# A change to a kernel

A Trainium2 kernel in raw Bass. Each change is traced through the code before it is run; then its result is given, and at the end why.

## The kernel

This version passes the check below. Parts that the changes do not touch are left out, as marked.

~~~python
from contextlib import ExitStack
import concourse.bass as bass
from concourse import mybir
F32 = mybir.dt.float32
F32R = mybir.dt.float32r
I32 = mybir.dt.int32
U32 = mybir.dt.uint32
ALU = mybir.AluOpType
ACT = mybir.ActivationFunctionType
AX = mybir.AxisListType
P = 128
BANK = 512
EPS = 1e-5
class Steps:
    def __init__(self, sem, names):
        self.sem, self.names = sem, names
    def at(self, run, name):
        return self.sem, run * len(self.names) + self.names.index(name) + 1
def rounds(background, order, steps, lanes):
    for _ in range(steps):
        for job in background[:lanes]:
            try:
                name = next(job)
            except StopIteration:
                background.remove(job)
                continue
            if name is not None:
                order.append(name)
def build(nc, x, ctx, lnm_g, lnm_b, lnl_g, lnl_b, Wq, Wkv, Wout, rw, rb, w1, w2, cq, ckv, cc, Wr, Wg, Wu, Wd, out):
    B, S, D = x.shape
    M = ctx.shape[1]
    INNER = Wq.shape[1]
    DH = 64
    H = INNER // DH
    E = rw.shape[1]
    F_B = w2.shape[1]
    F_D = Wd.shape[1]
    HC = 16
    DC = D // HC
    TPB = S // P
    NT = B * TPB
    KT = S // P
    TOPS_OF = TPB + 1
    PAIRS = H // 2
    N = B * S
    ROW = D + 2
    TILES_B = (N - E) // P + E
    TILES_D = (2 * N - E) // P + E
    KNOWN = [B - 1, 2]
    EARLY = [-(-(KNOWN[0] * S - E * (P - 1)) // P), -(-(2 * KNOWN[1] * S - E * (P - 1)) // P) - 1]
    LAG = (1, 2)
    GROUP = 4
    OTS = GROUP + 2
    ALL = B * PAIRS
    assert D == P and B * M == P and S == BANK and HC * M == BANK
    with ExitStack() as stack:
        def sb(name, *shape, dt=F32):
            return stack.enter_context(nc.sbuf_tensor(name, [P, *shape], dt))
        def sem(name):
            return stack.enter_context(nc.semaphore(name))
        X = sb("X", NT, D)
        NRM = sb("NRM", TPB, ROW)
        WC = sb("WC", 4, D)
        WKREP = WC[:, 3, :]
        CTX, CTXN, CT = (WC[:, i, :] for i in range(3))
        STATS = sb("STATS", B, TPB, 6)
        MV = sb("MV", B, TPB, 2)
        RSTD = sb("RSTD", B, TPB)
        NMR = sb("NMR", B, TPB)
        MINUS_HALF = sb("MINUS_HALF", TPB)
        IDENT = sb("IDENT", P)
        ONES = sb("ONES", P)
        GAINS = sb("GAINS", 4)
        GROWS = WC[0:4, 3, :]
        XT = sb("XT", S)
        CTH = sb("CTH", P, dt=F32R)
        CTL = sb("CTL", P, dt=F32R)
        CTRAW = sb("CTRAW", P)
        WOUT = sb("WOUT", PAIRS, D)
        KCH = sb("KCH", PAIRS, P, dt=F32R)
        KCF = sb("KCF", PAIRS, P)
        TOPS = sb("TOPS", TPB, 2, 2)
        TOPT = sb("TOPT", P + 16 * TPB)
        MINUS = sb("MINUS", P, dt=F32R)
        with ExitStack() as queries:
            QF = queries.enter_context(nc.sbuf_tensor("QF", [P, GROUP, S], F32))
            TOPROW = queries.enter_context(nc.sbuf_tensor("TOPROW", [P, GROUP, S], F32R))
        BIG = sb("BIG", 3, KT * INNER)
        V = BIG[:, 1:3, :].rearrange("p k (t n) -> p k t n", t=KT)
        VC = sb("VC", B, PAIRS // GROUP, P)
        PT = sb("PT", 4, KT, S)
        PTT = PT[:, :, :, :].rearrange("p a k n -> p (a k n)").rearrange("p (r t h n) -> p r t h n", r=2, t=KT, h=2)
        PTC = sb("PTC", 2, 2, S)
        WA = PT[:, 0:2, :, :].rearrange("p a k n -> p (a k n)")[:, 0:3 * INNER]
        PSUMS = sb("PSUMS", 2, 2, S)
        ROWS_F = sb("ROWS_F", GROUP + 1, 32)
        REC = sb("REC", S)
        RECS = sb("RECS", S, dt=F32R)
        SPREAD_F = PT[:, 2, 0, :].rearrange("p (a n) -> p a n", a=GROUP)
        MINUS_F = PT[:, 2, 1, 0:P]
        SPREAD = sb("SPREAD", GROUP, P, dt=F32R)
        OT = sb("OT", OTS, S)
        RW = sb("RW", 2, E)
        RB = sb("RB", E)
        RBT = RB[:, :].unsqueeze(1).broadcast_to([P, TPB, E])
        TIE = sb("TIE", TPB, E)
        ROUT = sb("ROUT", 2, 6, TPB, E)
        RSM = sb("RSM", 2, 8, TPB)
        FILL = sb("FILL", TPB)
        PLACE = sb("PLACE", 2, 3, TPB, E)
        SLOT = sb("SLOT", 2, 2, TPB, dt=I32)
        RUN = sb("RUN", 2, NT + 1, E)
        LOWER = sb("LOWER", P)
        JP = sb("JP", TILES_D)
        TOKEN = sb("TOKEN", NT)
        EMPTY = sb("EMPTY", ROW)
        LIN = sb("LIN", E * NT)
        INCL = sb("INCL", E, E)
        TAB = sb("TAB", 4, E)
        ROW_OF = sb("ROW_OF", TILES_D, dt=I32)
        DONE = sb("DONE", E)
        NEXT = sb("NEXT", E)
        LINB = sb("LINB", TILES_D)
        W_OF = sb("W_OF", TILES_D, dt=I32)
        IDX = sb("IDX", 8, dt=I32)
        DUMP = sb("DUMP", TILES_D)
        KREP = PT[:, 1, 0, 0:P]
        VREP = sb("VREP", B, DC)
        with ExitStack() as first:
            def sb1(name, *shape):
                return first.enter_context(nc.sbuf_tensor(name, [P, *shape], F32R))
            WH = sb1("WH", 3, INNER)
            WL = sb1("WL", 3, INNER)
            XTH = sb1("XTH", 2, S)
            XTL = sb1("XTL", 2, S)
            QH = sb1("QH", 2, S)
            QL = sb1("QL", 2, S)
            KH = sb1("KH", 2, S)
            KL = sb1("KL", 2, S)
        W2ALL = sb("W2ALL", E * F_B)
        SIL = sb("SIL", 3, BANK)
        XGT = sb("XGT", 3, P)
        XG = sb("XG", 8, ROW)
        PASSED = sb("PASSED", TILES_D, E)
        SHIFT = sb("SHIFT", TILES_D, E)
        HAS = sb("HAS", E, NT)
        TAB8 = sb("TAB8", E, E)
        LINROW = sb("LINROW", 2, TILES_D)
        WS = sb("WS", 2, 2, BANK)
        YS = sb("YS", 8, P)
        CMASK = sb("CMASK", HC)
        CMASK4 = sb("CMASK4", 4)
        CTREP = PT[:, 0, 2, :].rearrange("p (b c k) -> p b c k", b=B, c=4)
        C_BUFS = PTC[:, :, :, :].rearrange("p a b n -> p (a b n)")
        KBD = C_BUFS[:, 0:B * P].rearrange("p (b h k) -> p b h k", b=B, h=4)
        TOPC = C_BUFS[:, BANK:2 * BANK].rearrange("p (t c n) -> p t c n", t=TPB, c=4)
        TOPROWC = C_BUFS[:, 2 * BANK:3 * BANK]
        MINUSC = C_BUFS[:, 3 * BANK:3 * BANK + P]
        VBD = C_BUFS[:, 3 * BANK + P:3 * BANK + P + B * 32].rearrange("p (b n) -> p b n", b=B)
        SUMBD = C_BUFS[:, 3 * BANK + P + B * 32:3 * BANK + P + (B + 1) * 32]
        PSUM = stack.enter_context(nc.psum_tensor("PSUM", [P, 8, BANK], F32))
        W1G, W1U = BIG[:, 0, :], BIG[:, 1, :]
        WGUALL = BIG[:, 0, :]
        WDALL = BIG[:, 1, 0:E * 2 * F_D]
        INTS = [PSUMS[:, 0, i, 0:E * NT].bitcast(I32) for i in range(2)]
        TOKEN_INTS = PSUMS[:, 0, 0, E * NT:E * NT + NT].bitcast(I32)
        NORMS = [BIG[:, 2, i * TPB * ROW:(i + 1) * TPB * ROW] for i in range(2 * B - 1)]
        NORM = [NORMS[b].rearrange("p (t n) -> p t n", t=TPB) for b in range(B)]
        NORM2 = [NORMS[B + b].rearrange("p (t n) -> p t n", t=TPB) for b in range(B - 1)] + [NRM[:, :, :]]
        FEAT = [OT[:, b, :] for b in range(B)]
        QT = [NORMS[b][:, 0:S] for b in range(B)]
        OC = PSUMS[:, :, 0, :]
        def dram(name, rows, width):
            return nc.dram_tensor(name, [rows, width], F32, kind="Internal").ap()
        LIST = [dram("lists_b", E * N + TILES_B * P, ROW), dram("lists_d", E * N + TILES_D * P, ROW)]
        RES = [dram("results_b", N + TILES_B * P, D), dram("results_d", 2 * N + TILES_D * P, D)]
# ... lines 177 to 183 left out
        cleared = [sem("cleared_b"), sem("cleared_d")]
        s_sent = [[sem(f"rows_{w}{i}") for i in "01"] for w in "bd"]
        s_x = [sem(f"list_tile_{i}") for i in range(8)]
# ... lines 187 to 189 left out
        CONST = Steps(sem("consts"), ["ident0", "ident", "half", "ones", "empty0", "empty", "topt", "minus0", "rows0", "spread0",
                                      "minus1", "minus2", "rows1", "rows", "rows_c0", "rows_c1", "rows_c", "iota0", "iota2", "iota1",
                                      "spread1", "spread", "tie", "lower", "incl0", "incl", "run", "next"])
        s_lin = sem("lin")
        s_jp = sem("jp")
# ... lines 195 to 198 left out
        RUN_OF = {name: i for i, name in enumerate(runs)}
        LN = Steps(sem("ln"), ["stats", "aggr"])
        LNP = Steps(sem("ln_pool"), ["eps", "less", "rstd", "bias"])
        s_nrm = sem("normed")
        LNB = [Steps(sem(f"ln_{b}"), ["stats", "aggr"]) for b in range(B)]
        LNBP = [Steps(sem(f"ln_pool_{b}"), ["eps", "less", "rstd", "bias"]) for b in range(B)]
# ... lines 205 to 209 left out
        TURN_OF = {name: i + 1 for i, name in enumerate(turns)}
        s_tr = sem("lane_turned")
        CTD = Steps(sem("ctx_dve"), ["ct", "low", "raw"])
        s_cth = sem("ctx_high")
        XTD = Steps(sem("features_dve"), ["feat", "low"])
# ... lines 215 to 240 left out
        s_copied, s_index = sem("row_copies"), sem("row_numbers")
        TABLES = Steps(sem("tables"), ["has", "used", "mul", "shift", "incl", "incl2", "passed", "moved", "row", "row_of",
                                       "exp", "w_of"])
        EARLY_TABLES = Steps(sem("early_tables"), ["has", "used", "mul", "shift", "incl", "incl2", "passed", "moved", "row",
                                                   "row_of", "exp", "w_of", "done", "next", "base"])
        s_dump = sem("dump_rows")
        s_tx, s_xt, s_fill, s_idx = sem("list_turned"), sem("list_kept"), sem("fill"), sem("row_index")
        s_ws = sem("expert_weights_kept")
        s_gu, s_sil, s_hid = sem("gate_up"), sem("silu"), sem("hidden")
        s_dn, s_ysc = sem("down"), sem("scaled")
        CMASKS = Steps(sem("masks"), ["one", "from", "head", "topc", "minus0", "minus1", "minus2", "minus3", "minus4"])
        CD = Steps(sem("kv_dve"), ["wk", "ctrep", "krep", "vrep", "mask4"])
        CP = Steps(sem("kv_pe"), ["k", "v"])
        s_kb, s_vb = sem("kb"), sem("vb")
        s_taken = [sem("taken_b"), sem("taken_d")]
        CPP = [Steps(sem(f"c_pe{b}"), ["turn", "q", "top", "topturn", "scores", "sums", "pv", "made"]) for b in range(B)]
        CPA = [Steps(sem(f"c_act{b}"), ["feat", "q", "toprow", "exp0", "exp1"]) for b in range(B)]
        CPD = [Steps(sem(f"c_dve{b}"), ["top0", "top1", "rec", "normed"]) for b in range(B)]
        s_cadd = sem("c_added")
        TAKES_BANKS = {"values", "context_values", "qk", "top", "max_turn", "scores", "context_scores", "context_sums", "spread", "out", "a_turn", "r0_turn", "r0_logits", "r0_run"}
        ITERATION = (
# ... lines 262 to 264 left out
        def put(i, at, name, a):
            beside[i].setdefault(at, []).append((name, a))
# ... lines 267 to 322 left out
        last = 2 * B - 1
        for at in ITERATION:
# ... lines 325 to 353 left out
        SCORED = {step: i + 1 for i, step in enumerate(scored)}
        def scores_of(i):
            return SCORED["scores", (i, KT - 1)]
        def context_of(g):
            return SCORED["context_scores", g]
# ... lines 359 to 366 left out
        def rows_done(which, b):
            return s_sent[which][b % 2], 16 * TPB * (which + 1) * (b // 2 + 1)
        def over_e(v):
            return v.unsqueeze(2).broadcast_to([P, TPB, E])
        def stage(which):
            FF, tiles = (F_B, TILES_B) if which == 0 else (F_D, TILES_D)
            return FF, tiles, 0 if which == 0 else TILES_B
        def tile_banks(which, j):
            if which == 0:
                return (3 if j == 1 else 7, (2, 0)[j % 2], (6, 5)[j % 2]) if j < EARLY[0] else (6 + j % 2, (2, 0)[j % 2], 4 + j % 2)
            return (6, 5)[j] if j < 2 else (7, 5)[j % 2], j % 3, (6, 4)[j % 2]
        def fetched(g):
            return s_x[g % 8], 16 * (g // 8 + 1)
        def scattered(g):
            return s_y[g % 8], 16 * (g // 8 + 1)
        def sync_program(sp):
# ... lines 383 to 394 left out
            sp.dma_start(RB[:, :], rb.rearrange("(a e) -> a e", a=1).broadcast_to([P, E])).then_inc(ld_r, 16)
            sp.wait_ge(*CONST.at(0, "empty"))
            for which in range(2):
                view = LIST[which].rearrange("(p n) w -> p n w", p=P)
                n = LIST[which].shape[0] // P
                for i in range(4):
                    a, z = i * n // 4, (i + 1) * n // 4
                    sp.dma_start(view[:, a:z, :], EMPTY[:, :].unsqueeze(1).broadcast_to([P, z - a, ROW])).then_inc(cleared[which], 16)
            sp.wait_ge(*CTD.at(0, "raw"))
            sp.wait_ge(s_vctx, 1)
# ... lines 405 to 407 left out
            sp.wait_ge(s_pv, (B - 1) * PAIRS)
# ... lines 409 to 414 left out
            def gates_of(first, end):
                sp.dma_start(W1G.rearrange("p (e n) -> p e n", e=E)[:, first:end, :],
                             w1[first:end, :, 0:F_B].rearrange("e p n -> p e n")).then_inc(ld_w1, 16)
# ... lines 418 to 421 left out
            for which in range(2):
# ... lines 423 to 426 left out
                for j in range(n_tiles):
# ... lines 428 to 431 left out
                    if before + j >= 8:
                        sp.wait_ge(s_ysc, before + j - 7)
                    at = sp.value_load(ROW_OF[0:1, j:j + 1], min_val=0, max_val=E * N + (n_tiles - 1) * P)
                    sp.dma_start(XG[:, (before + j) % 8, :], LIST[which][bass.ds(at, P), :]).then_inc(s_x[(before + j) % 8], 16)
                for g in range(before + n_tiles - 8, before + n_tiles):
                    sp.wait_ge(*scattered(g))
                sp.wait_ge(s_kb, B)
                sp.wait_ge(s_vb, B + 1)
# ... lines 440 to 446 left out
                if which == 0:
                    sp.wait_ge(s_dn, TILES_B)
                    for i, w in enumerate((Wg, Wu)):
                        sp.dma_start(WGUALL.rearrange("p (e a n) -> p a e n", e=E, a=2)[:, i],
# ... lines 451 to 458 left out
        def pool_program(pool):
            pool.memset(IDENT[:, :], 0.0).then_inc(CONST.sem, 1)
            pool.wait_ge(*CONST.at(0, "ident0"))
            pool.affine_select(out=IDENT[:, :], in_=IDENT[:, :], compare_op=ALU.not_equal, fill=1.0, base=0,
                               pattern=[[-1, P]], channel_multiplier=1).then_inc(CONST.sem, 1)
            pool.memset(MINUS_HALF[:, :], -0.5).then_inc(CONST.sem, 1)
            pool.memset(ONES[:, :], 1.0).then_inc(CONST.sem, 1)
            pool.memset(EMPTY[:, :], 0.0).then_inc(CONST.sem, 1)
            pool.wait_ge(*CONST.at(0, "empty0"))
            pool.memset(EMPTY[:, D:D + 1], -1.0).then_inc(CONST.sem, 1)
            pool.wait_ge(*CONST.at(0, "half"))
            def constants():
                pool.memset(TOPT[:, :], 0.0).then_inc(CONST.sem, 1)
                pool.memset(MINUS_F, 0.0).then_inc(CONST.sem, 1)
                pool.memset(ROWS_F[:, :, :], 1.0).then_inc(CONST.sem, 1)
                pool.memset(SPREAD_F, 0.0).then_inc(CONST.sem, 1)
                for k in range(2):
                    pool.wait_ge(*CONST.at(0, f"minus{k}"))
                    pool.affine_select(out=MINUS_F, in_=MINUS_F, compare_op=ALU.not_equal, fill=-1.0, base=-64 * k,
                                       pattern=[[0, P]], channel_multiplier=1).then_inc(CONST.sem, 1)
                pool.wait_ge(*CONST.at(0, "rows0"))
                pool.memset(ROWS_F[:, 0:GROUP, 0:GROUP], 0.0).then_inc(CONST.sem, 1)
                pool.wait_ge(*CONST.at(0, "rows1"))
                for p in range(GROUP):
                    last = pool.memset(ROWS_F[:, p, p:p + 1], 1.0)
                last.then_inc(CONST.sem, 1)
                pool.memset(ROWS_F[:, GROUP, 0:GROUP], 1.0).then_inc(CONST.sem, 1)
                pool.wait_ge(*CONST.at(0, "rows_c0"))
                pool.affine_select(out=ROWS_F[:, GROUP, 0:GROUP], in_=ROWS_F[:, GROUP, 0:GROUP], compare_op=ALU.is_ge, fill=0.0,
                                   base=0, pattern=[[-M, GROUP]], channel_multiplier=1).then_inc(CONST.sem, 1)
                pool.wait_ge(*CONST.at(0, "rows_c1"))
                pool.affine_select(out=ROWS_F[:, GROUP, 0:GROUP], in_=ROWS_F[:, GROUP, 0:GROUP], compare_op=ALU.is_ge, fill=0.0,
                                   base=M - 1, pattern=[[M, GROUP]], channel_multiplier=-1).then_inc(CONST.sem, 1)
                pool.iota(INTS[0][:, 0:TILES_D], [[P, TILES_D]], base=0, channel_multiplier=1).then_inc(CONST.sem, 1)
                pool.iota(TOKEN_INTS, [[S, B], [1, TPB]], base=0, channel_multiplier=TPB).then_inc(CONST.sem, 1)
                pool.iota(INTS[1][:, :], [[P, E * NT]], base=0, channel_multiplier=0).then_inc(CONST.sem, 1)
                for k in range(2):
                    pool.wait_ge(*CONST.at(0, f"spread{k}"))
                    for p in range(GROUP):
                        for half in range(2):
                            part = SPREAD_F[:, p, 64 * half:64 * half + 64]
                            last = pool.affine_select(out=part, in_=part, compare_op=ALU.not_equal, fill=1.0,
                                                      base=-(64 * k + 32 * half + p), pattern=[[0, 64]], channel_multiplier=1)
                    last.then_inc(CONST.sem, 1)
                for i in range(E):
                    last = pool.memset(TIE[:, :, i:i + 1], float(E - i))
                last.then_inc(CONST.sem, 1)
                pool.wait_ge(*CONST.at(0, "ones"))
                pool.affine_select(out=LOWER[:, :], in_=ONES[:, :], compare_op=ALU.is_gt, fill=0.0, base=0, pattern=[[1, P]],
                                   channel_multiplier=-1).then_inc(CONST.sem, 1)
                pool.memset(INCL[:, :, :], 1.0).then_inc(CONST.sem, 1)
                pool.wait_ge(*CONST.at(0, "incl0"))
                pool.affine_select(out=INCL[:, :, :], in_=INCL[:, :, :], compare_op=ALU.is_ge, fill=0.0, base=0,
                                   pattern=[[1, E], [-1, E]], channel_multiplier=0).then_inc(CONST.sem, 1)
                for which in range(2):
                    for i in range(E):
                        last = pool.memset(RUN[:, which, 0, i:i + 1], float(i * N))
                last.then_inc(CONST.sem, 1)
                pool.memset(NEXT[:, E - 1:E], float(N)).then_inc(CONST.sem, 1)
            def scale_and_bias(lane, made, normed, run, j, n, twice=False):
                pool.wait_ge(*lane.at(run, "aggr"))
                if run:
                    pool.wait_ge(normed, run)
                if twice:
                    pool.tensor_scalar(RSTD[:, j, 0:n], MV[:, j, 0:n, 1], 1.0 + EPS, EPS * EPS, ALU.mult, ALU.add).then_inc(made.sem, 1)
                else:
                    pool.tensor_scalar(RSTD[:, j, 0:n], MV[:, j, 0:n, 1], EPS, None, ALU.add).then_inc(made.sem, 1)
                pool.tensor_scalar(NMR[:, j, 0:n], MV[:, j, 0:n, 0], -1.0, None, ALU.mult).then_inc(made.sem, 1)
                pool.wait_ge(*made.at(run, "eps"))
                pool.tensor_tensor(RSTD[:, j, 0:n], RSTD[:, j, 0:n], MINUS_HALF[:, 0:n], ALU.pow).then_inc(made.sem, 1)
                pool.wait_ge(*made.at(run, "rstd"))
                pool.tensor_tensor(NMR[:, j, 0:n], NMR[:, j, 0:n], RSTD[:, j, 0:n], ALU.mult).then_inc(made.sem, 1)
            def send(which, b, rows, parts):
                for k, t in parts:
                    pool.indirect_dma_start(
                        LIST[which], bass.IndirectOffsetOnAxis(ap=SLOT[:, b % 2, k, t:t + 1].bitcast(U32), axis=0),
                        rows[k][:, t, :], None).then_inc(s_sent[which][b % 2], 16)
            def scatter(which, j):
                g = stage(which)[2] + j
                pool.wait_ge(s_idx, g + 1)
                pool.wait_ge(s_ysc, g + 1)
                pool.indirect_dma_start(
                    RES[which], bass.IndirectOffsetOnAxis(ap=IDX[:, g % 8:g % 8 + 1].bitcast(U32), axis=0),
                    YS[:, g % 8, :], None).then_inc(s_y[g % 8], 16)
            scale_and_bias(LN, LNP, s_nrm, RUN_OF["ctx"], 1, 1)
            scale_and_bias(LN, LNP, s_nrm, RUN_OF["a", 0], 0, TPB, twice=True)
            constants()
            for name, a, place, banks in order_a:
# ... lines 547 to 550 left out
                elif name == "r0_send":
                    pool.wait_ge(cleared[0], 64)
# ... lines 553 to 585 left out
                elif name == "kv_spread":
                    pool.wait_ge(*CD.at(0, "mask4"))
                    for b in range(B):
                        pool.tensor_tensor(KBD[:, b, :, :], CMASK4[:, :].unsqueeze(2).broadcast_to([P, 4, M]),
                                           KREP[:, b * M:(b + 1) * M].unsqueeze(1).broadcast_to([P, 4, M]), ALU.mult).then_inc(s_kb, 1)
                        pool.tensor_tensor(VBD[:, b, :].rearrange("p (h d) -> p h d", h=4),
                                           ROWS_F[:, GROUP, 0:4].unsqueeze(2).broadcast_to([P, 4, DC]),
                                           VREP[:, b, :].unsqueeze(1).broadcast_to([P, 4, DC]), ALU.mult).then_inc(s_vb, 1)
                elif name == "ev":
                    scatter(0, a)
            for j in range(EARLY[0], TILES_B):
                scatter(0, j)
            for name, a in order_c:
                if name == "c_scale":
                    scale_and_bias(LNB[a], LNBP[a], s_nrmb[a], 0, a, TPB)
                elif name == "r_scale":
                    scale_and_bias(LNB[a], LNBP[a], s_nrmb[a], 1, a, TPB)
                    pool.wait_ge(*CPP[a].at(0, "scores"))
                    pool.tensor_scalar(NORM[a][:, :, D], TOKEN[:, a * TPB:(a + 1) * TPB], 0.0, None, ALU.add).then_inc(s_index, 1)
                    pool.tensor_scalar(NORM2[a][:, :, D], TOKEN[:, a * TPB:(a + 1) * TPB], float(N), None, ALU.add).then_inc(s_index, 1)
                elif name == "r_front":
                    pool.wait_ge(cleared[1], 64)
                    pool.wait_ge(s_copied, a + 1)
                    pool.wait_ge(s_index, 2 * (a + 1))
                    pool.wait_ge(*RD1[a].at(0, "slot"))
                    send(1, a, [NORM[a], NORM2[a]], [(0, t) for t in range(TPB)])
# ... lines 612 to 616 left out
            def normalise(run, j, src, dst, n, made=LNP, normed=s_nrm):
                act.wait_ge(*made.at(run, "bias"))
                for t in range(n):
                    last = act.activation(dst(t), src(t), ACT.Identity, scale=RSTD[:, j, t:t + 1], bias=NMR[:, j, t:t + 1])
                last.then_inc(normed, 1)
            def x_of(b):
                return lambda t: X[:, b * TPB + t, :]
            def nrm(t):
                return NRM[:, t, 0:D]
            normalise(RUN_OF["ctx"], 1, lambda t: CTX, lambda t: CTXN, 1)
            def round_weights(w, ld):
                act.wait_ge(ld, 16)
                act.activation(WH[:, w, :], WA[:, w * INNER:(w + 1) * INNER], ACT.Copy).then_inc(s_wh, 1)
            def round_context_keys(part):
                act.wait_ge(s_kc, part + 1)
                act.activation(KCH[:, part * GROUP:(part + 1) * GROUP, :].rearrange("p n m -> p (n m)"), PSUM[:, 7 - part, :],
                               ACT.Copy).then_inc(s_kch, 1)
            def keep_weights(which, j):
                FF, n_tiles, before = stage(which)
                g = before + j
                if j in (0, EARLY[which]):
                    act.wait_ge(*(TABLES if j else EARLY_TABLES).at(which, "w_of"))
                if j == 0:
                    act.wait_ge(*((ld_w1, 48) if which == 0 else (ld_d1, 32)))
                if g >= 2:
                    act.wait_ge(s_gu, g - 1)
                n = 2 * FF // BANK
                at = act.value_load(W_OF[0:1, j:j + 1], min_val=0, max_val=(E - 1) * BANK)
                act.activation(WS[:, g % 2, 0:n, :], BIG[:, 0:n, bass.ds(at, BANK)], ACT.Copy).then_inc(s_ws, 1)
            def silu(which, j):
                FF, n_tiles, before = stage(which)
                g = before + j
                act.wait_ge(s_gu, g + 1)
                if g >= 3:
                    act.wait_ge(s_dn, g - 2)
                act.activation(SIL[:, g % 3, 0:FF], PSUM[:, tile_banks(which, j)[1], 0:FF], ACT.Silu).then_inc(s_sil, 1)
            def experts(which, first):
                n_tiles = stage(which)[1]
                keep_weights(which, first)
                keep_weights(which, first + 1)
                for j in range(first, n_tiles):
                    silu(which, j)
                    if j + 2 < n_tiles:
                        keep_weights(which, j + 2)
# ... lines 661 to 665 left out
            def split_features(b):
                k = b % 2
                act.wait_ge(*XTD.at(b, "feat"))
                if b >= 2:
                    act.wait_ge(s_qk, (b - 1) * PAIRS)
                    act.wait_ge(s_vp, (b - 1) * KT)
                act.activation(XTH[:, k, :], XT[:, :], ACT.Copy).then_inc(s_xth, 1)
# ... lines 673 to 795 left out
        def vector_program(dve):
            def x_of(b):
                return lambda t: X[:, b * TPB + t, :]
            def features(b, bank):
                dve.wait_ge(s_tr, TURN_OF["a", b])
                dve.wait_ge(s_gk, 1)
                if b > 0:
                    dve.wait_ge(s_xth, b)
                    dve.wait_ge(*XTD.at(b - 1, "low"))
                if b > 2:
                    dve.wait_ge(*RP0.at(b - 3, "logits"))
                dve.tensor_scalar(XT[:, :], PSUM[:, bank, :], GAINS[:, 0:1], GAINS[:, 1:2], ALU.mult, ALU.add).then_inc(XTD.sem, 1)
            def split_features(b):
                k = b % 2
                dve.wait_ge(s_xth, b + 1)
                dve.wait_ge(*XTD.at(b, "feat"))
                dve.tensor_tensor(XTL[:, k, :], XT[:, :], XTH[:, k, :].bitcast(F32), ALU.subtract).then_inc(XTD.sem, 1)
            def mean_and_variance(run, j, src, n, lane=LN, normed=s_nrm):
                if run:
                    dve.wait_ge(normed, run)
                for t in range(n):
                    last = dve.bn_stats(STATS[:, j, t, :], src(t))
                last.then_inc(lane.sem, 1)
                dve.wait_ge(*lane.at(run, "stats"))
                for t in range(n):
                    last = dve.bn_aggr(MV[:, j, t, :], STATS[:, j, t, :])
                last.then_inc(lane.sem, 1)
# ... lines 823 to 828 left out
            def rest_of_weights(w, nth):
                dve.wait_ge(s_wh, nth)
                dve.tensor_tensor(WL[:, w, :], WA[:, w * INNER:(w + 1) * INNER], WH[:, w, :].bitcast(F32), ALU.subtract).then_inc(s_wl, 1)
            def keep_context_keys(part):
                dve.wait_ge(s_kch, part + 1)
                dve.tensor_copy(KCF[:, part * GROUP:(part + 1) * GROUP, :].rearrange("p n m -> p (n m)"),
                                PSUM[:, 7 - part, :]).then_inc(s_kcf, 1)
# ... lines 836 to 862 left out
            def route(which, step, b, steps, run, rows, bank):
# ... lines 864 to 867 left out
                def after(name):
                    dve.wait_ge(*steps.at(run, name))
                def tell(i):
                    i.then_inc(steps.sem, 1)
# ... lines 872 to 932 left out
                else:
                    dve.wait_ge(s_jp, 2)
                    after("rc")
                    tell(dve.tensor_scalar(rows[0][:, :, D], TOKEN[:, b * TPB:(b + 1) * TPB], 0.0, None, ALU.add))
                    tell(dve.tensor_copy(rows[0][:, :, D + 1], rc))
            def add_to_x(b, bank, made, added, before):
                xb = X[:, b * TPB:(b + 1) * TPB, :]
                dve.wait_ge(*made)
                if before:
                    dve.wait_ge(*before)
                dve.tensor_tensor(xb, xb, PSUM[:, bank, :].rearrange("p (t n) -> p t n", t=TPB), ALU.add).then_inc(added, 1)
            def tables(which, early, part):
# ... lines 945 to 952 left out
                def after(name):
                    dve.wait_ge(*steps.at(run, name))
                def tell(i):
                    i.then_inc(steps.sem, 1)
# ... lines 957 to 1014 left out
            TABLE_PARTS = ("used", "shift", "passed", "moved", "rows", "columns")
            def dump_rows(which):
                FF, n_tiles, before = stage(which)
                if which == 1:
                    dve.wait_ge(s_idx, TILES_B)
                dve.tensor_scalar(DUMP[:, 0:n_tiles], JP[:, 0:n_tiles], float((which + 1) * N + 1), None, ALU.add).then_inc(s_dump, 1)
            def keep_x(which, j):
                g = stage(which)[2] + j
                r = g % 8
                dve.wait_ge(s_tx, g + 1)
                if g >= 3:
                    dve.wait_ge(s_gu, g - 2)
                dve.tensor_copy(XGT[:, g % 3, :], PSUM[:, tile_banks(which, j)[0], 0:P]).then_inc(s_xt, 1)
                o = FILL[:, g % TPB:g % TPB + 1]
                dve.wait_ge(*fetched(g))
                dve.wait_ge(s_dump, which + 1)
                if g >= TPB:
                    dve.wait_ge(s_idx, g - TPB + 1)
                dve.tensor_scalar(o, XG[:, r, D:D + 1], 0.0, DUMP[:, j:j + 1], ALU.is_lt, ALU.mult).then_inc(s_fill, 1)
                dve.wait_ge(s_fill, g + 1)
                if g >= 8:
                    dve.wait_ge(*scattered(g - 8))
                dve.tensor_tensor(IDX[:, r:r + 1], o, XG[:, r, D:D + 1], ALU.add).then_inc(s_idx, 1)
            def gated(which, j):
                FF, n_tiles, before = stage(which)
                bank = tile_banks(which, j)[1]
                up = PSUM[:, bank + 1, :] if FF == BANK else PSUM[:, bank, FF:2 * FF]
                sl = SIL[:, (before + j) % 3, 0:FF]
                dve.wait_ge(s_sil, before + j + 1)
                dve.tensor_tensor(sl, sl, up, ALU.mult).then_inc(s_hid, 1)
            def scaled(which, j):
                g = stage(which)[2] + j
                dve.wait_ge(s_dn, g + 1)
                if g >= 8:
                    dve.wait_ge(*scattered(g - 8))
                dve.tensor_scalar(YS[:, g % 8, :], PSUM[:, tile_banks(which, j)[2], 0:D], XG[:, g % 8, D + 1:D + 2], None,
                                  ALU.mult).then_inc(s_ysc, 1)
            def experts(which, first):
                n_tiles = stage(which)[1]
                keep_x(which, first)
                keep_x(which, first + 1)
                for j in range(first, n_tiles + LAG[which]):
                    if which == 1 and j < len(TABLE_PARTS):
                        tables(which, False, TABLE_PARTS[j])
                    if j < n_tiles:
                        gated(which, j)
                    if j + 2 < n_tiles:
                        keep_x(which, j + 2)
                    if j >= first + LAG[which]:
                        scaled(which, j - LAG[which])
            for name, a, place, banks in order_a:
                if name == "context_kept":
                    keep_context_keys(a)
                elif name == "counters":
                    dve.wait_ge(*CONST.at(0, "iota0"))
                    dve.tensor_copy(JP[:, :], INTS[0][:, 0:TILES_D]).then_inc(s_jp, 1)
                    dve.wait_ge(*CONST.at(0, "iota2"))
                    dve.tensor_copy(TOKEN[:, :], TOKEN_INTS).then_inc(s_jp, 1)
                    dve.wait_ge(*CONST.at(0, "iota1"))
                    dve.tensor_copy(LIN[:, :], INTS[1][:, :]).then_inc(s_lin, 1)
                elif name == "qk":
                    dve.wait_ge(s_qkh, 3 * a + 2)
# ... lines 1077 to 1146 left out
                elif name == "e_tables":
                    for part in (TABLE_PARTS[0:4], (), ("columns",), ("done",))[a]:
                        tables(0, True, part)
                    if a == 2:
                        dump_rows(0)
# ... lines 1152 to 1159 left out
                elif name == "kv_copies":
                    dve.wait_ge(ld_c, 48)
                    dve.tensor_copy(WKREP.rearrange("p (h d) -> p h d", h=HC),
                                    WC[:, 2, 0:DC].unsqueeze(1).broadcast_to([P, HC, DC])).then_inc(CD.sem, 1)
                    dve.wait_ge(s_pv, ALL - 1)
                    dve.wait_ge(s_ps, 3 * (ALL - 1))
# ... lines 1166 to 1175 left out
            def take_back(which, k, b):
                xb = X[:, b * TPB:(b + 1) * TPB, :]
                dve.wait_ge(s_back[k][b], 32 if which == 1 and k == 0 else 16)
                if k:
                    dve.wait_ge(s_taken[which], b + 1)
                else:
                    dve.wait_ge(*((s_add, 2 * (b + 1)) if which == 0 else (s_cadd, b + 1)))
                dve.tensor_tensor(xb, xb, PT[:, 2 * k, b, :].rearrange("p (t n) -> p t n", t=TPB), ALU.add).then_inc(s_taken[which], 1)
            for name, a in order_c:
# ... lines 1185 to 1220 left out
                elif name == "e_tables":
                    for part in TABLE_PARTS + ("done",):
                        tables(1, True, part)
                    dump_rows(1)
# ... lines 1225 to 1228 left out
        def tensor_program(pe):
            free = {i: None for i in range(8)}
            def claim(*banks):
                for bank in banks:
                    if free[bank]:
                        pe.wait_ge(*free[bank])
            def release(banks, by):
                for bank in banks:
                    free[bank] = by
            def turned(bank, src, n, done):
                claim(bank)
                for t in range(n):
                    last = pe.transpose(PSUM[:, bank, t * P:(t + 1) * P], src(t), IDENT[:, :])
                last.then_inc(done, 1)
            def three(dst, aH, aL, bH, bL):
                pe.matmul(dst, aH, bH, start=True, stop=False)
                pe.matmul(dst, aH, bL, start=False, stop=False)
                return pe.matmul(dst, aL, bH, start=False, stop=True)
            def keep_busy(bank, n):
                claim(bank)
                for _ in range(n):
                    pe.matmul(PSUM[:, bank, :], MINUS[:, :], SPREAD[:, :, :], start=True, stop=True)
            column = [{}, {}]
            def read_column(which, j):
                column[which][j] = pe.value_load(W_OF[0:1, j:j + 1], min_val=0, max_val=(E - 1) * BANK)
            def turn_x(which, j):
                g = stage(which)[2] + j
                bank = tile_banks(which, j)[0]
                pe.wait_ge(*fetched(g))
                claim(bank)
                if j in (0, EARLY[which]):
                    pe.wait_ge(*(TABLES if j else EARLY_TABLES).at(which, "w_of"))
                    read_column(which, j)
                pe.transpose(PSUM[:, bank, 0:P], XG[:, g % 8, 0:D], IDENT[:, :]).then_inc(s_tx, 1)
                free[bank] = s_xt, g + 1
            def gate_up(which, j):
                FF, n_tiles, before = stage(which)
                g = before + j
                bank = tile_banks(which, j)[1]
                both = (bank, bank + 1) if FF == BANK else (bank,)
                pe.wait_ge(s_xt, g + 1)
                claim(*both)
                pe.wait_ge(s_ws, g + 1)
                for f in range(2 * FF // P):
                    n, c = divmod(f * P, BANK)
                    last = pe.matmul(PSUM[:, bank + n, c:c + P], WS[:, g % 2, n, c:c + P], XGT[:, g % 3, :], start=True, stop=True)
                if j + 1 < n_tiles and j + 1 != EARLY[which]:
                    read_column(which, j + 1)
                last.then_inc(s_gu, 1)
                release(both, (s_hid, g + 1))
# ... lines 1279 to 1292 left out
            def experts(which, first):
                n_tiles = stage(which)[1]
                turn_x(which, first)
                turn_x(which, first + 1)
                for j in range(first, n_tiles + LAG[which]):
                    if j < n_tiles:
                        gate_up(which, j)
                    if j + 2 < n_tiles:
                        turn_x(which, j + 2)
                    if j >= first + LAG[which]:
                        down(which, j - LAG[which])
# ... lines 1304 to 1313 left out
            def turn_nrm(run, bank, free_by):
                pe.wait_ge(s_nrm, run + 1)
                turned(bank, lambda t: NRM[:, t, 0:D], TPB, s_tr)
                free[bank] = free_by
            def context_keys(part):
                claim(7 - part)
                for pr in range(part * GROUP, (part + 1) * GROUP):
                    c = slice(pr * P, (pr + 1) * P)
                    last = three(PSUM[:, 7 - part, pr % GROUP * P:(pr % GROUP + 1) * P], WH[:, 1, c], WL[:, 1, c], CTH[:, :], CTL[:, :])
                last.then_inc(s_kc, 1)
                free[7 - part] = s_kcf, part + 1
# ... lines 1325 to 1627 left out
            def _(eng):
                sync_program(eng)
            @block.gpsimd
            def _(eng):
                pool_program(eng)
            @block.scalar
            def _(eng):
                scalar_program(eng)
            @block.vector
            def _(eng):
                vector_program(eng)
            @block.tensor
            def _(eng):
                tensor_program(eng)
_INS = ['x', 'ctx_1024', 'L0_xattn_ln_m_g', 'L0_xattn_ln_m_b', 'L0_xattn_ln_l_g', 'L0_xattn_ln_l_b', 'L0_xattn_Wq',
        'L0_xattn_Wkv', 'L0_xattn_Wout', 'L0_ffn_router_w', 'L0_ffn_router_b', 'L0_ffn_w1', 'L0_ffn_w2', 'L1_xattn_w_q',
        'L1_xattn_w_kv', 'L1_xattn_w_concat', 'L1_ffn_Wr', 'L1_ffn_Wg', 'L1_ffn_Wu', 'L1_ffn_Wd']
def kernel(**inputs):
# ... lines 1646 to 1651 left out
    for name in _INS:
        a = _np.ascontiguousarray(inputs[name])
        arrays[f"in_{name}"] = a
        args.append(nc.dram_tensor(f"in_{name}", a.shape, _mybir.dt.from_np(a.dtype), kind="ExternalInput").ap())
    shape = _np.shape(inputs["x"])
    args.append(nc.dram_tensor("out_x", shape, _mybir.dt.float32, kind="ExternalOutput").ap())
# ... lines 1658 to 1660 left out
~~~

## The check

Each version is built for the chip and then run in the instruction-level simulator with its race detector on. The run must end, and the outputs must be finite and agree with the reference within bounds. A version can fail by a data race, a semaphore race, a deadlock, NaN or inf, wrong values, a read of memory that it has not written, or a refusal by the build. The simulator fills memory that was never written with NaN and refuses most reads of bytes that still belong to an earlier tile. The race detector takes semaphore waits and drains, with what follows from them, as order. Queue order serves between TensorE's matmuls and transposes, except in the row-tile case below; on another engine it does not order a compute instruction's write after an earlier compute instruction's read, whatever the distance. It also counts as data races, when nothing orders them, two engines on one PSUM bank and 32-partition quadrant, reads included; two matmuls from different row tiles of one tiling mode into one bank and quadrant; and two Pool instructions in which different Q7 cores both read or both write the same 16 partitions, the cores being counted from each operand's start partition. A wait on an engine's compute instruction covers its earlier compute instructions. Most reads of SBUF or PSUM bytes last written under another tensor's name are refused, padding included.

## Change 1, to the kernel above

~~~diff
--- before.py
+++ after.py
@@ -50,6 +50,7 @@
     EARLY = [-(-(KNOWN[0] * S - E * (P - 1)) // P), -(-(2 * KNOWN[1] * S - E * (P - 1)) // P) - 1]
     LAG = (1, 2)
     GROUP = 4
+    RING = 12
     OTS = GROUP + 2
     ALL = B * PAIRS
     assert D == P and B * M == P and S == BANK and HC * M == BANK
@@ -106,12 +107,10 @@
         TIE = sb("TIE", TPB, E)
         ROUT = sb("ROUT", 2, 6, TPB, E)
         RSM = sb("RSM", 2, 8, TPB)
-        FILL = sb("FILL", TPB)
         PLACE = sb("PLACE", 2, 3, TPB, E)
         SLOT = sb("SLOT", 2, 2, TPB, dt=I32)
         RUN = sb("RUN", 2, NT + 1, E)
         LOWER = sb("LOWER", P)
-        JP = sb("JP", TILES_D)
         TOKEN = sb("TOKEN", NT)
         EMPTY = sb("EMPTY", ROW)
         LIN = sb("LIN", E * NT)
@@ -122,8 +121,6 @@
         NEXT = sb("NEXT", E)
         LINB = sb("LINB", TILES_D)
         W_OF = sb("W_OF", TILES_D, dt=I32)
-        IDX = sb("IDX", 8, dt=I32)
-        DUMP = sb("DUMP", TILES_D)
         KREP = PT[:, 1, 0, 0:P]
         VREP = sb("VREP", B, DC)
         with ExitStack() as first:
@@ -140,7 +137,9 @@
         W2ALL = sb("W2ALL", E * F_B)
         SIL = sb("SIL", 3, BANK)
         XGT = sb("XGT", 3, P)
-        XG = sb("XG", 8, ROW)
+        LIST_ROWS = [E * N + TILES_B * P, E * N + TILES_D * P]
+        NUMBERS = [sb(f"NUMBERS_{w}", LIST_ROWS[i] // P, dt=I32)[:, :] for i, w in enumerate("bd")]
+        XG = sb("XG", RING, ROW)
         PASSED = sb("PASSED", TILES_D, E)
         SHIFT = sb("SHIFT", TILES_D, E)
         HAS = sb("HAS", E, NT)
@@ -173,7 +172,7 @@
         def dram(name, rows, width):
             return nc.dram_tensor(name, [rows, width], F32, kind="Internal").ap()
         LIST = [dram("lists_b", E * N + TILES_B * P, ROW), dram("lists_d", E * N + TILES_D * P, ROW)]
-        RES = [dram("results_b", N + TILES_B * P, D), dram("results_d", 2 * N + TILES_D * P, D)]
+        RES = [dram("results_b", N + LIST_ROWS[0], D), dram("results_d", 2 * N + LIST_ROWS[1], D)]
         x_v = x.rearrange("b (p t) d -> p b t d", p=P)
         out_v = out.rearrange("b (p t) d -> p b t d", p=P)
         ld_x = [sem(f"ld_x{b}") for b in range(B)]
@@ -187,8 +186,8 @@
         s_y = [sem(f"result_rows_{i}") for i in range(8)]
         s_back = [[sem(f"back_b{b}") for b in range(B)], [sem(f"back_d{b}") for b in range(B)]]
         s_stored = sem("stored")
-        CONST = Steps(sem("consts"), ["ident0", "ident", "half", "ones", "empty0", "empty", "topt", "minus0", "rows0", "spread0",
-                                      "minus1", "minus2", "rows1", "rows", "rows_c0", "rows_c1", "rows_c", "iota0", "iota2", "iota1",
+        CONST = Steps(sem("consts"), ["ident0", "ident", "half", "ones", "empty", "numbers", "topt", "minus0", "rows0", "spread0",
+                                      "minus1", "minus2", "rows1", "rows", "rows_c0", "rows_c1", "rows_c", "iota2", "iota1",
                                       "spread1", "spread", "tie", "lower", "incl0", "incl", "run", "next"])
         s_lin = sem("lin")
         s_jp = sem("jp")
@@ -243,8 +242,7 @@
                                        "exp", "w_of"])
         EARLY_TABLES = Steps(sem("early_tables"), ["has", "used", "mul", "shift", "incl", "incl2", "passed", "moved", "row",
                                                    "row_of", "exp", "w_of", "done", "next", "base"])
-        s_dump = sem("dump_rows")
-        s_tx, s_xt, s_fill, s_idx = sem("list_turned"), sem("list_kept"), sem("fill"), sem("row_index")
+        s_tx, s_xt = sem("list_turned"), sem("list_kept")
         s_ws = sem("expert_weights_kept")
         s_gu, s_sil, s_hid = sem("gate_up"), sem("silu"), sem("hidden")
         s_dn, s_ysc = sem("down"), sem("scaled")
@@ -395,7 +393,7 @@
             sp.dma_start(RB[:, :], rb.rearrange("(a e) -> a e", a=1).broadcast_to([P, E])).then_inc(ld_r, 16)
             sp.wait_ge(*CONST.at(0, "empty"))
             for which in range(2):
-                view = LIST[which].rearrange("(p n) w -> p n w", p=P)
+                view = LIST[which].rearrange("(n p) w -> p n w", p=P)
                 n = LIST[which].shape[0] // P
                 for i in range(4):
                     a, z = i * n // 4, (i + 1) * n // 4
@@ -405,6 +403,12 @@
             sp.dma_start(WC[:, 0, :], cq).then_inc(ld_c, 16)
             sp.dma_start(WC[:, 1, :], cc).then_inc(ld_c, 16)
             sp.dma_start(WC[:, 2, 0:2 * DC], ckv).then_inc(ld_c, 16)
+            sp.wait_ge(*CONST.at(0, "numbers"))
+            for which in range(2):
+                view = LIST[which].rearrange("(n p) w -> p n w", p=P)
+                sp.wait_ge(cleared[which], 64)
+                with nc.allow_non_contiguous_dma(reason="one number of each row"):
+                    sp.dma_start(view[:, :, D:D + 1], NUMBERS[which].bitcast(F32).unsqueeze(2)).then_inc(cleared[which], 16)
             sp.wait_ge(s_pv, (B - 1) * PAIRS)
             sp.dma_start(W1U.rearrange("p (e n) -> p e n", e=E), w1[:, :, F_B:].rearrange("e p n -> p e n")).then_inc(ld_w1, 16)
             sp.wait_ge(s_qk, ALL)
@@ -429,10 +433,12 @@
                         sp.wait_ge(*TABLES.at(which, "row_of"))
                         for b in (B - 2, B - 1):
                             sp.wait_ge(*rows_done(which, b))
+                    if before + j >= RING:
+                        sp.wait_ge(*scattered(before + j - RING))
                     if before + j >= 8:
-                        sp.wait_ge(s_ysc, before + j - 7)
+                        sp.wait_ge(*fetched(before + j - 8))
                     at = sp.value_load(ROW_OF[0:1, j:j + 1], min_val=0, max_val=E * N + (n_tiles - 1) * P)
-                    sp.dma_start(XG[:, (before + j) % 8, :], LIST[which][bass.ds(at, P), :]).then_inc(s_x[(before + j) % 8], 16)
+                    sp.dma_start(XG[:, (before + j) % RING, :], LIST[which][bass.ds(at, P), :]).then_inc(s_x[(before + j) % 8], 16)
                 for g in range(before + n_tiles - 8, before + n_tiles):
                     sp.wait_ge(*scattered(g))
                 sp.wait_ge(s_kb, B)
@@ -464,8 +470,9 @@
             pool.memset(MINUS_HALF[:, :], -0.5).then_inc(CONST.sem, 1)
             pool.memset(ONES[:, :], 1.0).then_inc(CONST.sem, 1)
             pool.memset(EMPTY[:, :], 0.0).then_inc(CONST.sem, 1)
-            pool.wait_ge(*CONST.at(0, "empty0"))
-            pool.memset(EMPTY[:, D:D + 1], -1.0).then_inc(CONST.sem, 1)
+            for which in range(2):
+                last = pool.iota(NUMBERS[which], [[P, LIST_ROWS[which] // P]], base=(which + 1) * N, channel_multiplier=1)
+            last.then_inc(CONST.sem, 1)
             pool.wait_ge(*CONST.at(0, "half"))
             def constants():
                 pool.memset(TOPT[:, :], 0.0).then_inc(CONST.sem, 1)
@@ -489,7 +496,6 @@
                 pool.wait_ge(*CONST.at(0, "rows_c1"))
                 pool.affine_select(out=ROWS_F[:, GROUP, 0:GROUP], in_=ROWS_F[:, GROUP, 0:GROUP], compare_op=ALU.is_ge, fill=0.0,
                                    base=M - 1, pattern=[[M, GROUP]], channel_multiplier=-1).then_inc(CONST.sem, 1)
-                pool.iota(INTS[0][:, 0:TILES_D], [[P, TILES_D]], base=0, channel_multiplier=1).then_inc(CONST.sem, 1)
                 pool.iota(TOKEN_INTS, [[S, B], [1, TPB]], base=0, channel_multiplier=TPB).then_inc(CONST.sem, 1)
                 pool.iota(INTS[1][:, :], [[P, E * NT]], base=0, channel_multiplier=0).then_inc(CONST.sem, 1)
                 for k in range(2):
@@ -535,10 +541,9 @@
                         rows[k][:, t, :], None).then_inc(s_sent[which][b % 2], 16)
             def scatter(which, j):
                 g = stage(which)[2] + j
-                pool.wait_ge(s_idx, g + 1)
                 pool.wait_ge(s_ysc, g + 1)
                 pool.indirect_dma_start(
-                    RES[which], bass.IndirectOffsetOnAxis(ap=IDX[:, g % 8:g % 8 + 1].bitcast(U32), axis=0),
+                    RES[which], bass.IndirectOffsetOnAxis(ap=XG[:, g % RING, D:D + 1].bitcast(U32), axis=0),
                     YS[:, g % 8, :], None).then_inc(s_y[g % 8], 16)
             scale_and_bias(LN, LNP, s_nrm, RUN_OF["ctx"], 1, 1)
             scale_and_bias(LN, LNP, s_nrm, RUN_OF["a", 0], 0, TPB, twice=True)
@@ -549,7 +554,7 @@
                 elif name == "r0_rstd":
                     scale_and_bias(LN, LNP, s_nrm, RUN_OF["r0", a], 0, TPB)
                 elif name == "r0_send":
-                    pool.wait_ge(cleared[0], 64)
+                    pool.wait_ge(cleared[0], 80)
                     pool.wait_ge(*RD0.at(a, "wt0"))
                     send(0, a, [NRM], [(0, t) for t in range(TPB)])
                 elif name == "scores" and a[1] in ((1, 2, 3) if a[0] < ALL - 1 else (1,)):
@@ -601,10 +606,10 @@
                 elif name == "r_scale":
                     scale_and_bias(LNB[a], LNBP[a], s_nrmb[a], 1, a, TPB)
                     pool.wait_ge(*CPP[a].at(0, "scores"))
-                    pool.tensor_scalar(NORM[a][:, :, D], TOKEN[:, a * TPB:(a + 1) * TPB], 0.0, None, ALU.add).then_inc(s_index, 1)
-                    pool.tensor_scalar(NORM2[a][:, :, D], TOKEN[:, a * TPB:(a + 1) * TPB], float(N), None, ALU.add).then_inc(s_index, 1)
+                    pool.tensor_scalar(NORM[a][:, :, D].bitcast(I32), TOKEN[:, a * TPB:(a + 1) * TPB], 0.0, None, ALU.add).then_inc(s_index, 1)
+                    pool.tensor_scalar(NORM2[a][:, :, D].bitcast(I32), TOKEN[:, a * TPB:(a + 1) * TPB], float(N), None, ALU.add).then_inc(s_index, 1)
                 elif name == "r_front":
-                    pool.wait_ge(cleared[1], 64)
+                    pool.wait_ge(cleared[1], 80)
                     pool.wait_ge(s_copied, a + 1)
                     pool.wait_ge(s_index, 2 * (a + 1))
                     pool.wait_ge(*RD1[a].at(0, "slot"))
@@ -931,9 +936,9 @@
                         after("sum")
                         tell(dve.reciprocal(rc, sm))
                 else:
-                    dve.wait_ge(s_jp, 2)
+                    dve.wait_ge(s_jp, 1)
                     after("rc")
-                    tell(dve.tensor_scalar(rows[0][:, :, D], TOKEN[:, b * TPB:(b + 1) * TPB], 0.0, None, ALU.add))
+                    tell(dve.tensor_scalar(rows[0][:, :, D].bitcast(I32), TOKEN[:, b * TPB:(b + 1) * TPB], 0.0, None, ALU.add))
                     tell(dve.tensor_copy(rows[0][:, :, D + 1], rc))
             def add_to_x(b, bank, made, added, before):
                 xb = X[:, b * TPB:(b + 1) * TPB, :]
@@ -1013,28 +1018,12 @@
                                                   op0=ALU.add, op1=ALU.subtract))
                     tell(dve.tensor_scalar(LINB[0:1, 0:n_tiles - n], LIN[0:1, 0:n_tiles - n], DONE[0:1, 0:1], None, ALU.add))
             TABLE_PARTS = ("used", "shift", "passed", "moved", "rows", "columns")
-            def dump_rows(which):
-                FF, n_tiles, before = stage(which)
-                if which == 1:
-                    dve.wait_ge(s_idx, TILES_B)
-                dve.tensor_scalar(DUMP[:, 0:n_tiles], JP[:, 0:n_tiles], float((which + 1) * N + 1), None, ALU.add).then_inc(s_dump, 1)
             def keep_x(which, j):
                 g = stage(which)[2] + j
-                r = g % 8
                 dve.wait_ge(s_tx, g + 1)
                 if g >= 3:
                     dve.wait_ge(s_gu, g - 2)
                 dve.tensor_copy(XGT[:, g % 3, :], PSUM[:, tile_banks(which, j)[0], 0:P]).then_inc(s_xt, 1)
-                o = FILL[:, g % TPB:g % TPB + 1]
-                dve.wait_ge(*fetched(g))
-                dve.wait_ge(s_dump, which + 1)
-                if g >= TPB:
-                    dve.wait_ge(s_idx, g - TPB + 1)
-                dve.tensor_scalar(o, XG[:, r, D:D + 1], 0.0, DUMP[:, j:j + 1], ALU.is_lt, ALU.mult).then_inc(s_fill, 1)
-                dve.wait_ge(s_fill, g + 1)
-                if g >= 8:
-                    dve.wait_ge(*scattered(g - 8))
-                dve.tensor_tensor(IDX[:, r:r + 1], o, XG[:, r, D:D + 1], ALU.add).then_inc(s_idx, 1)
             def gated(which, j):
                 FF, n_tiles, before = stage(which)
                 bank = tile_banks(which, j)[1]
@@ -1047,7 +1036,7 @@
                 dve.wait_ge(s_dn, g + 1)
                 if g >= 8:
                     dve.wait_ge(*scattered(g - 8))
-                dve.tensor_scalar(YS[:, g % 8, :], PSUM[:, tile_banks(which, j)[2], 0:D], XG[:, g % 8, D + 1:D + 2], None,
+                dve.tensor_scalar(YS[:, g % 8, :], PSUM[:, tile_banks(which, j)[2], 0:D], XG[:, g % RING, D + 1:D + 2], None,
                                   ALU.mult).then_inc(s_ysc, 1)
             def experts(which, first):
                 n_tiles = stage(which)[1]
@@ -1066,8 +1055,6 @@
                 if name == "context_kept":
                     keep_context_keys(a)
                 elif name == "counters":
-                    dve.wait_ge(*CONST.at(0, "iota0"))
-                    dve.tensor_copy(JP[:, :], INTS[0][:, 0:TILES_D]).then_inc(s_jp, 1)
                     dve.wait_ge(*CONST.at(0, "iota2"))
                     dve.tensor_copy(TOKEN[:, :], TOKEN_INTS).then_inc(s_jp, 1)
                     dve.wait_ge(*CONST.at(0, "iota1"))
@@ -1147,8 +1134,6 @@
                 elif name == "e_tables":
                     for part in (TABLE_PARTS[0:4], (), ("columns",), ("done",))[a]:
                         tables(0, True, part)
-                    if a == 2:
-                        dump_rows(0)
                 elif name == "table":
                     tables(0, False, TABLE_PARTS[a])
                 elif name == "ek":
@@ -1221,7 +1206,6 @@
                 elif name == "e_tables":
                     for part in TABLE_PARTS + ("done",):
                         tables(1, True, part)
-                    dump_rows(1)
             experts(1, 0)
             for k in range(2):
                 for b in range(B):
@@ -1259,7 +1243,7 @@
                 if j in (0, EARLY[which]):
                     pe.wait_ge(*(TABLES if j else EARLY_TABLES).at(which, "w_of"))
                     read_column(which, j)
-                pe.transpose(PSUM[:, bank, 0:P], XG[:, g % 8, 0:D], IDENT[:, :]).then_inc(s_tx, 1)
+                pe.transpose(PSUM[:, bank, 0:P], XG[:, g % RING, 0:D], IDENT[:, :]).then_inc(s_tx, 1)
                 free[bank] = s_xt, g + 1
             def gate_up(which, j):
                 FF, n_tiles, before = stage(which)
~~~

### Trace

1. Hunks in order.
- `RING = 12`: a ring depth for `XG`.
- `FILL`, `JP`, `IDX`, `DUMP` are removed.
- `LIST_ROWS` and `NUMBERS_b`/`NUMBERS_d` (int32) are allocated between `XGT` and `XG`; `XG` grows from 8 to 12 slots.
- `RES` grows to N + LIST_ROWS rows.
- `CONST` loses "empty0" and "iota0" and gains "numbers"; `s_dump`, `s_fill`, `s_idx` go.
- The list view becomes "(n p)". SP writes `NUMBERS` into column D of `LIST`, adding 16 to `cleared`.
- SP's tile fetch waits on `scattered(g-12)` and `fetched(g-8)`.
- Pool: two iotas replace the -1 memset, and the INTS[0] iota goes. `scatter` takes its index from `XG` column D. The waits on `cleared` become 80. Row numbers are written as int32.
- DVE: `s_jp` falls to 1; `dump_rows` and the index arithmetic go. DVE and PE use `% RING`.

2. Sizes. `HC * M == BANK` gives M=32, and `B * M == P` gives B=4, so TPB=4, NT=16, N=2048. E is not printed as a number. `W1G` spans KT*INNER and FF equals BANK for stage 0. With two context-key parts of GROUP=4, PAIRS=8 and INNER=1024, so E*512=4096 and E=8. Then TILES_B=15+8=23, TILES_D=31+8=39, and LIST rows are 19328 and 21376, which is 151 and 167 numbers per partition.

3. `CONST` counts. Pool emits ident0=1, ident=2, half=3, ones=4, empty=5, then the second iota=6 ("numbers"). The first iota has no increment, but a wait on an engine's compute instruction covers its earlier compute instructions. "iota0" leaves both the list and the code. The counts agree.

4. `cleared`. Four DMAs give 64; SP waits for 64, then adds 16, making 80. Pool waits for 80. The number DMA overwrites column D only after the clears have landed, and the row sends come after it. Could the change of view leave rows uncleared? "(n p)" split at n*i/4 still covers n from 0 to 150 and 0 to 166 whole. This closes.

5. Fetch and ring. Tile g=12 writes slot 0 and waits for `scattered(0)`. That scatter waits for `s_ysc`, which follows the `XG[..., D+1]` read and, through down, gate_up and `s_xt`, the transpose. Tile g=8 shares `s_x[0]` with g=0 and waits for `fetched(0)` = 16 first, so two DMAs never share the semaphore in flight. A tile at g=61 waits on `scattered(49)`, whose Pool instruction depends only on tiles up to 53. No cycle appears in the printed lines.

6. Index values. A real token row holds its integer number from `TOKEN`, written through `.bitcast(I32)`. An unfilled row r holds (which+1)*N + r, unique and below the new `RES` row count. EMPTY's column D is now 0 but is overwritten. Step 1's removed `fetched(g)` wait in `keep_x` is still implied by `s_tx`, since PE waits for it before transposing. `s_jp` now has one increment, from TOKEN, and its wait is 1.

7. Where does `NUMBERS` lie? It is allocated by `sb` after the `first` block has closed. The tensors of `first` are WH 12288 B, WL 12288 B, then XTH, XTL, QH, QL, KH and KL at 4096 B each, 49152 B in all. Without reuse of that space the outer tensors (about 159 KB by the step 2 sizes) plus these plus the later ones (about 47.5 KB) would exceed about 208 KiB, so the later tensors do lie on top. The peak through `first` is about 159292+49152=208444 B, under about 212,800 B. The later group is 16384+6144+1536+604+668+6240+1248+1248+512+256+312+8192+4096+80=47520 B, so it fits under the 49152 B.

8. Offsets from the start of `first`: W2ALL 0 to 16384, SIL to 22528, XGT to 24064, NUMBERS_b 24064 to 24668, NUMBERS_d 24672 to 25340. WL covers 12288 to 24576 and XTH begins at 24576. So NUMBERS_b lies on the last 512 bytes of WL (columns 896 to 1023 of w=2) and the first 92 bytes of XTH, and NUMBERS_d lies on XTH[:, 0]. The other later tensors serve the expert phase; `NUMBERS` is written at Pool's very start, while `first` is still to be used.

9. Who writes those bytes before the DMA read? Pool's iota writes first. ACT's `normalise(RUN_OF["ctx"], ...)` waits for Pool's "bias", issued after the iotas. It precedes the definition of `round_weights`, so the WH copies appear to follow it. DVE's `rest_of_weights(2)` waits for `s_wh` and then writes all 1024 columns of `WL[:, 2, :]`, over NUMBERS_b. ACT's `split_features(0)` writes `XTH[:, 0, :]`, over both tables. None of these waits on the number DMA.

10. When does SP read? After `CTD` "raw", `sp.wait_ge(s_vctx, 1)`, "numbers" and `cleared` 64. The writer of `s_vctx` is left out; its name and the "context_values" step indicate context values, whose product needs w=2. On that reading WL[2] has already been written when the wait passes. The DMA of `NUMBERS[0]` then reads 512 bytes per partition last written as WL, which is refused.

11. Could it instead be reported as a race? XTH's write by ACT has no printed order against the DMA read, so an unordered pair is possible there. If XTH is written later, the WL bytes are met first, at the read. If it is written earlier, both conditions meet at the same DMA. Were the bytes let through, the lists would hold float bits as row numbers.

12. Weighing: semaphores, ring, index values and space close. The fault is lifetime: an early constant placed in memory that `first` still uses. The forecast is a refused read of `NUMBERS_b` over WL bytes, with a data race against XTH or WL as the second possibility, since the order behind `s_vctx` is not printed.

Verdict before the run: it reads memory that it has not written, or goes out of bounds (chance of passing: 4 in 100).

### Result

The version read memory that it had not written, or went out of bounds.

~~~text
RuntimeError: Attempt to read data for sbuf tensor NUMBERS_b (id: 70) accessed memory that's potentially conflicting with
  - WL (line 128, 
~~~

## Trying a fix

Steps 8 to 10 found it: the message's NUMBERS_b and WL are that overlap; the list is cut after WL. NUMBERS needs space outside `first`. The 12-slot XG also moves PASSED to LINROW up 2080 bytes, likely onto live QH, so XG goes behind them.

~~~diff
--- before.py
+++ after.py
@@ -124,4 +124,6 @@
         KREP = PT[:, 1, 0, 0:P]
         VREP = sb("VREP", B, DC)
+        LIST_ROWS = [E * N + TILES_B * P, E * N + TILES_D * P]
+        NUMBERS = [sb(f"NUMBERS_{w}", LIST_ROWS[i] // P, dt=I32)[:, :] for i, w in enumerate("bd")]
         with ExitStack() as first:
             def sb1(name, *shape):
@@ -138,7 +140,4 @@
         SIL = sb("SIL", 3, BANK)
         XGT = sb("XGT", 3, P)
-        LIST_ROWS = [E * N + TILES_B * P, E * N + TILES_D * P]
-        NUMBERS = [sb(f"NUMBERS_{w}", LIST_ROWS[i] // P, dt=I32)[:, :] for i, w in enumerate("bd")]
-        XG = sb("XG", RING, ROW)
         PASSED = sb("PASSED", TILES_D, E)
         SHIFT = sb("SHIFT", TILES_D, E)
@@ -146,4 +145,5 @@
         TAB8 = sb("TAB8", E, E)
         LINROW = sb("LINROW", 2, TILES_D)
+        XG = sb("XG", RING, ROW)
         WS = sb("WS", 2, 2, BANK)
         YS = sb("YS", 8, P)
~~~

NUMBERS before `first` keeps its bytes for the whole kernel. The peak becomes 208444 + 1272 = 209716 B, under about 212,800 B, with about 3,100 B for padding. PASSED to LINROW end at offset 27640, before XTL at 28672, so early tables stay off QH. XG then ends at 33888. WS, YS and the masks still lie 2080 B higher than in the passing kernel, over parts of QL, KH and KL; their left-out order is the main risk. Chance of passing: 80 in 100.

The patched version passed the check.

The run confirms that the fault is cured: `NUMBERS` shares no bytes with `first` (not run on a chip). The patch drops no wait and no part of the change, and permanently spends 1272 B per partition. Moving `XG` behind `LINROW` guessed at left-out order: "likely onto live QH" is not shown. `WS` and the end of `XG` also lie over parts of `QH`, which the try does not list. The order of `XG`, `WS`, `YS` and the masks passed as well.

## Why change 1 failed

The deciding rule is the check's: most reads of SBUF or PSUM bytes last written under another tensor's name are refused. A closed allocation scope gives its bytes to later tensors, and the names alone put no order between the two uses. Before the change no constant that `CONST` counts lay there: the numbers for unfilled rows came from `JP` and `DUMP`, both allocated before `first`.

A chip would be harmed: the first 512 bytes per partition of `NUMBERS_b` would hold `WL` when the DMA reads them, so float bits would go into column D of `LIST[0]` as row numbers for `scatter` (not run).

The trace in hindsight. The forecast was right, and steps 7 to 10 decided it. Two details are loose, and neither touches the verdict: step 1's N + LIST_ROWS rows holds for `results_b`, while `results_d` has 2N + LIST_ROWS; and step 8's "the other later tensors serve the expert phase" is too broad, since "kv_spread" uses `CMASK4`. The sizes in steps 2, 7 and 8 rest on E=8 and INNER=1024, partly inferred; the message confirms the overlap with `WL`. Step 10 guessed what `s_vctx` counts, its increment being left out; the refusal shows that `WL` bytes had been written by the read. Step 11's possible race against `XTH` comes from the same placement, and the patched version, with `NUMBERS` moved, does not have it.

To carry over. When a change adds a tensor after a scoped allocation has closed, check whether its first write can come before the last use of the freed tensors on the same bytes. Unless an order keeps all uses of the one before all uses of the other, the new tensor must lie outside those bytes.
